# A change to a kernel

A Trainium2 kernel in raw Bass. Each change is traced through the code before it is run; then its result is given, and at the end why.

## The inputs

From the reference program:

~~~python
kernel_name = 'mk_rec_standalone_d1_rec_r8_88d6e7'
~~~

The reference program's inputs, by name, type and shape:

~~~text
r_visual: float32 [2048, 256]
r_user_id: int32 [2048]
r_hour: int32 [2048]
r_scale: float32 [2048, 1]
r_gender: int32 [2048]
r_age: int32 [2048]
r_attribute: int32 [2048]
L0_rec_user_emb: float32 [125000, 64]
L0_rec_hour_emb: float32 [24, 64]
L0_rec_gender_emb: float32 [2, 64]
L0_rec_age_emb: float32 [8, 64]
L0_rec_attr_emb: float32 [40, 64]
L0_rec_visu_w: float32 [64, 256]
L0_rec_visu_b: float32 [64]
L0_rec_fm_w: float32 [2, 125074]
L0_rec_fm_b: float32 [2]
L0_rec_w1: float32 [512, 384]
L0_rec_b1: float32 [512]
L0_rec_w2: float32 [512, 512]
L0_rec_b2: float32 [512]
L0_rec_w3: float32 [2, 512]
L0_rec_b3: float32 [2]
~~~

## The kernel

This version passes the check below. Parts that the changes do not touch are left out, as marked.

~~~python
import concourse.bass as bass
from concourse import mybir
from contextlib import ExitStack
P = 128
ROWS = 2048
GROUP = 256
TILES_PER_GROUP = GROUP // P
GROUPS = ROWS // GROUP
TILES = ROWS // P
EMB = 64
VIS = 256
HIDDEN = 512
HALF = HIDDEN // 2
KT = HIDDEN // P
FIELD_SIZES = (24, 2, 8, 40)
LOOKUP = sum(FIELD_SIZES)
BIAS_ROWS = 2
ROWS_A = LOOKUP + BIAS_ROWS
ROWS_B = LOOKUP - FIELD_SIZES[0]
USERS = 125000
VOCAB = USERS + LOOKUP
FM_COLS = 2 * EMB + 4
TAIL = TILES - 2 * TILES_PER_GROUP
ALONE = TILES - 2
FOLD_COLS = 2 * P
EARLY_COLS = FOLD_COLS + 3
VISW_COLS = 2 * EMB + 1
ADDED_TILES = 2
def rec_program(nc, visual, user_ids, lookup_inputs, scale_cols, user_emb, fm_user, hidden1_w, fold_w,
                early_in_dram, visu_w, identity, bias1, lookup_tables, w2, out_rows, out):
    fp32 = mybir.dt.float32
    fp32r = mybir.dt.float32r
    bf16 = mybir.dt.bfloat16
    i32 = mybir.dt.int32
    ALU = mybir.AluOpType
    ACT = mybir.ActivationFunctionType
    AX = mybir.AxisListType.X
    ctx = ExitStack()
    with ctx:
        def sb(name, shape, dt=fp32):
            return ctx.enter_context(nc.sbuf_tensor(name, shape, dt))
        def pb(name, shape, dt=fp32):
            return ctx.enter_context(nc.psum_tensor(name, shape, dt))
        def sem(name):
            return ctx.enter_context(nc.semaphore(name))
        def r(ap):
            return ap.bitcast(fp32r)
        ids = sb("ids", [P, TILES], i32)
        lookup_in = sb("lookup_in", [P, GROUPS, 2, GROUP], i32)
# ... lines 50 to 63 left out
        tab = sb("tab", [ROWS_A, FM_COLS])
        w2_raw = sb("w2_raw", [P, KT, HIDDEN])
        out_b = sb("out_b", [P, 3, HIDDEN])
        b2_b = out_b[:, 0, :]
        w3_b = out_b[:, 1:3, :]
        warm = sb("warm", [P, HIDDEN], bf16)
        visw_both = sb("visw_both", [P, 2, P])
        visw_lo = visw_both[:, :, 0:EMB]
        visw_hi = visw_both[:, :, EMB:P]
        w1_hi = sb("w1_hi", [P, HIDDEN])
        w1_lo = sb("w1_lo", [P, HIDDEN])
        w2_hi = sb("w2_hi", [P, KT, HIDDEN])
        w2_lo = sb("w2_lo", [P, KT, HIDDEN])
# ... lines 77 to 96 left out
        h_hi = sb("h_hi", [P, 2, KT, GROUP])
# ... lines 98 to 105 left out
        sum_sq = sb("sum_sq", [P, TILES])
        user_norm = sb("user_norm", [P, TILES])
        scale2 = sb("scale2", [P, TILES])
        norms = sb("norms", [P, 4, TILES])
        base_lin = sb("base_lin", [P, TILES, 2])
        base = sb("base", [P, TILES, 2])
        hidden2 = sb("hidden2", [P, ADDED_TILES, HIDDEN])
        dot_sink = sb("dot_sink", [P, 4, 2, HIDDEN])
        mlp = sb("mlp", [P, TILES, 2])
        half_dots = sb("half_dots", [P, 2])
        last_base = sb("last_base", [P, 2])
        logits = sb("logits", [P, ALONE, 2])
        top = sb("top", [P, ALONE])
# ... lines 119 to 128 left out
        ps_l2 = [pb(f"ps_l2_{j}", [P, HIDDEN]) for j in range(4)]
# ... lines 130 to 136 left out
        lookups_in = [sem(f"lookups_in{g}") for g in range(GROUPS)]
        visual_in = [sem(f"visual_in{g}") for g in range(GROUPS)]
        w1_in = sem("w1_in")
        w2_in = [sem(f"w2_in{k}") for k in range(KT)]
        out_rows_in = sem("out_rows_in")
        scale_c_in = sem("scale_c_in")
        user_in = [sem(f"user_in{g}") for g in range(GROUPS)]
        fm_rows_in = sem("fm_rows_in")
        out_done = sem("out_done")
        dve_step = sem("dve_step")
        act_step = sem("act_step")
        emb_idx_ready = sem("emb_idx_ready")
        fm_idx_ready = sem("fm_idx_ready")
        tables_tanh = sem("tables_tanh")
# ... lines 151 to 155 left out
        w2_hi_done = [sem(f"w2_hi_done{k}") for k in range(KT)]
        w2_lo_done = [sem(f"w2_lo_done{k}") for k in range(KT)]
        tab_hi_done = sem("tab_hi_done")
        tab_lo_done = sem("tab_lo_done")
        warm_zeroed = sem("warm_zeroed")
        bias_zeroed = sem("bias_zeroed")
        fold_marked = sem("fold_marked")
        fold_seeded = sem("fold_seeded")
        dots_done = sem("dots_done")
        scale_rounded = sem("scale_rounded")
        scale_merged = sem("scale_merged")
        hots_ready = sem("hots_ready")
        plain_ready = sem("plain_ready")
# ... lines 169 to 188 left out
        l2_seeded = sem("l2_seeded")
# ... lines 190 to 204 left out
        def tiles(g):
            return slice(g * TILES_PER_GROUP, (g + 1) * TILES_PER_GROUP)
        def codes(g):
            return lookup_in[:, g, 0, :]
        def scales(g):
            return lookup_in[:, g, 1, :].bitcast(fp32)
        def fold_bank(half):
            return (ps_fm, ps_l2[2])[half][:, 0:HALF]
        def xa_bank(g):
            return ps_xa
        def inputs_of(g):
            return xa_bank(g)[:, GROUP:2 * GROUP]
        def first_bank(m):
            return ps_h[m][:, 0, :] if m < 2 else ps_fm[:, (m - 2) * GROUP:(m - 1) * GROUP]
        def first_part(n):
            return (ps_h[n][:, 0, :], slice(n, n + 1)) if n < 2 else (ps_fm[:], slice(2, 4))
        def last_half(half):
            return ps_l2[(3, 0)[half]][:, half * HALF:(half + 1) * HALF]
        block = ctx.enter_context(nc.Block())
        @block.sync
        def _(sp):
            def group_in(g):
                sp.dma_start(vis_in[:, g], visual[:, g]).then_inc(visual_in[g], 16)
                sp.dma_start(lookup_in[:, g], lookup_inputs[:, g]).then_inc(lookups_in[g], 16)
            def w2_chunk(k):
                sp.dma_start(w2_raw[:, k, :], w2[:, k, :]).then_inc(w2_in[k], 16)
            sp.dma_start(ids[:], user_ids).then_inc(ids_in, 16)
            sp.dma_start(early[:], early_in_dram).then_inc(early_in, 16)
            sp.dma_start(fold_w_sb[:], fold_w).then_inc(fold_in, 16)
            sp.dma_start(visw_in[:], visu_w).then_inc(visw_in_done, 16)
            group_in(0)
            sp.dma_start(w1_raw[:], hidden1_w).then_inc(w1_in, 16)
            sp.dma_start(ident[:], identity).then_inc(ident_in, 16)
            sp.dma_start(vis_in[:, 1], visual[:, 1]).then_inc(visual_in[1], 16)
            w2_chunk(0)
            w2_chunk(1)
            w2_chunk(2)
            w2_chunk(3)
            sp.dma_start(lookup_in[:, 1], lookup_inputs[:, 1]).then_inc(lookups_in[1], 16)
            sp.dma_start(tab[:, 0:2 * EMB + 2], lookup_tables).then_inc(tab_in, 16)
            sp.dma_start(scale_c[:], scale_cols).then_inc(scale_c_in, 16)
            sp.dma_start(out_b[:], out_rows.rearrange("(a j) n -> a j n", a=1)
                         .to_broadcast([P, 3, HIDDEN])).then_inc(out_rows_in, 16)
            for g in range(2, GROUPS):
                group_in(g)
            sp.wait_ge(probs_done, 3)
            sp.dma_start(out, probs[:]).then_inc(out_done, 16)
            sp.wait_ge(out_done, 16)
        @block.gpsimd
        def _(pool):
            def gather_users(lo, hi):
                for t in range(lo, hi):
                    nc.gpsimd.indirect_dma_start(
                        out=user_rows[:, t, :], out_offset=None, in_=user_emb,
                        in_offset=bass.IndirectOffsetOnAxis(ap=emb_idx[:, t:t + 1], axis=0),
                    ).then_inc(user_in[t // TILES_PER_GROUP], 16)
            nc.gpsimd.memset(fold_bias[:], 0.0).then_inc(bias_zeroed, 1)
            pool.wait_ge(emb_idx_ready, 1)
            gather_users(0, 4)
            pool.wait_ge(w2_in[KT - 1], 16)
            gather_users(4, TILES)
            pool.wait_ge(fm_idx_ready, 1)
            for t in range(TILES):
                nc.gpsimd.indirect_dma_start(
                    out=fm_rows[:, t, :], out_offset=None, in_=fm_user,
                    in_offset=bass.IndirectOffsetOnAxis(ap=fm_idx[:, t:t + 1], axis=0),
                ).then_inc(fm_rows_in, 16)
            for g in range(GROUPS):
                pool.wait_ge(user_in[g], 16 * TILES_PER_GROUP)
            pool.wait_ge(fm_taken, GROUPS - 2)
            nc.gpsimd.tensor_tensor(out=fm_total[:, 0:TAIL, :], in0=fm_sum[:, 0:TAIL, :],
                                    in1=user_rows[:, 0:TAIL, :], op=ALU.add).then_inc(totals_ready, 1)
            pool.wait_ge(totals_ready, 1)
            nc.gpsimd.tensor_tensor(out=fm_sq[:, 0:TAIL, :], in0=fm_total[:, 0:TAIL, :],
                                    in1=fm_total[:, 0:TAIL, :], op=ALU.mult).then_inc(squares_ready, 1)
            for g in range(GROUPS - 2, GROUPS):
                pool.wait_ge(fm_taken, g + 1)
                nc.gpsimd.tensor_tensor(out=fm_total[:, tiles(g), :], in0=fm_sum[:, tiles(g), :],
                                        in1=user_rows[:, tiles(g), :], op=ALU.add).then_inc(totals_ready, 1)
            both = lambda x: x.rearrange("p (t a) -> p t a", a=1).to_broadcast([P, ALONE, 2])
            pool.wait_ge(dots_done, ALONE)
            pool.wait_ge(base_done, 1)
            nc.gpsimd.tensor_tensor(out=logits[:], in0=mlp[:, 0:ALONE, :], in1=base[:, 0:ALONE, :],
                                    op=ALU.add).then_inc(early_logits, 1)
            pool.wait_ge(early_top, 1)
            nc.gpsimd.tensor_tensor(out=shifted[:], in0=logits[:], in1=both(top[:]),
                                    op=ALU.subtract).then_inc(logits_shifted, 1)
            pool.wait_ge(exp_done, 1)
            nc.gpsimd.tensor_tensor(out=denom[:, 0:ALONE], in0=expd[:, 0:ALONE, 0], in1=expd[:, 0:ALONE, 1],
                                    op=ALU.add).then_inc(early_sums, 1)
            pool.wait_ge(early_inv, 1)
            nc.gpsimd.tensor_tensor(out=probs[:, 0:ALONE, :], in0=expd[:, 0:ALONE, :], in1=both(inv[:, 0:ALONE]),
                                    op=ALU.mult).then_inc(probs_done, 1)
        @block.scalar
        def _(act):
            def round_scale(g, parity):
                act.wait_ge(lookups_in[g], 16)
                if g >= 2:
                    act.wait_ge(scale_merged, g - 1)
                nc.scalar.activation(scale_signed[:, parity, :].bitcast(fp32r), scales(g), ACT.Copy,
                                     scale=sign_of).then_inc(scale_rounded, 1)
            def visual_hi(g, parity):
                act.wait_ge(visual_in[g], 16)
                nc.scalar.activation(r(vis_hi[:, parity, :, :]), vis_in[:, g], ACT.Copy).then_inc(vis_hi_done, 1)
            def projection_rest(g):
                act.wait_ge(vis_ready, g + 1)
                if g >= 1:
                    act.wait_ge(vis_summed, g)
                nc.scalar.activation(vis_rest[EMB:P, :], xa_bank(g)[0:EMB, 0:GROUP],
                                     ACT.Copy).then_inc(vis_rest_done, 1)
            def inputs_hi(g, parity):
                act.wait_ge(xa_ready, g + 1)
                act.wait_ge(vis_summed, g + 1)
                nc.scalar.activation(r(xa_hi[:, parity, :]), inputs_of(g), ACT.Identity,
                                     bias=visb).then_inc(xa_hi_done, 1)
            def fm_scale(g, parity):
                act.wait_ge(fm_ready, g + 1)
                ps = ps_fm[:, 0:TILES_PER_GROUP * FM_COLS].rearrange("p (t c) -> p t c", c=FM_COLS)
                nc.scalar.activation(fm_small[:, tiles(g), :], ps[:, :, 2 * EMB:FM_COLS], ACT.Copy)
                for t in range(TILES_PER_GROUP):
                    tile = g * TILES_PER_GROUP + t
                    last = nc.scalar.activation(face_scaled[:, parity, t, :], ps[:, t, EMB:2 * EMB], ACT.Copy,
                                                scale=scale_c[:, tile:tile + 1])
                last.then_inc(fm_face_done, 1)
            def user_norms(g):
                act.wait_ge(user_in[g], 16 * TILES_PER_GROUP)
                for t in range(g * TILES_PER_GROUP, (g + 1) * TILES_PER_GROUP):
                    last = nc.scalar.activation(norm_out[:, t, :], user_rows[:, t, :], ACT.Square,
                                                accum_out=user_norm[:, t:t + 1])
                last.then_inc(user_norm_done, 1)
            def total_norms(g):
                act.wait_ge(totals_ready, g - (GROUPS - 2) + 2)
                for t in range(g * TILES_PER_GROUP, (g + 1) * TILES_PER_GROUP):
                    last = nc.scalar.activation(total_out[:, t - TAIL, :], fm_total[:, t, :], ACT.Square,
                                                accum_out=sum_sq[:, t:t + 1])
                last.then_inc(sum_sq_done, 1)
            def hidden_hi(g, parity, j):
                act.wait_ge(h_ready, (g - 1) * 2 + j + 1)
                nc.scalar.activation(r(h_hi[:, parity, 2 * j:2 * j + 2, :]), ps_h[j][:],
                                     ACT.Relu).then_inc(h_hi_done, 1)
            def first_hi(n):
                bank, ks = first_part(n)
                act.wait_ge(first_ready, n + 1)
                nc.scalar.activation(r(h_hi[:, 0, ks, :]).rearrange("p k r -> p (k r)"), bank,
                                     ACT.Relu).then_inc(first_hi_done, 1)
            def seed(tile):
                if tile >= 4:
                    act.wait_ge(dots_done, tile - 3)
                elif tile == 2:
                    act.wait_ge(fold_lo_done, 2)
                nc.scalar.activation(ps_l2[tile % 4][:], b2_b, ACT.Copy).then_inc(l2_seeded, 1)
            def fold_half_hi(half):
                act.wait_ge(fold_done, half + 1)
                hc = slice(half * HALF, (half + 1) * HALF)
                nc.scalar.activation(r(fold_hi[:, hc]), fold_bank(half), ACT.Copy).then_inc(fold_hi_done, 1)
            def w2_split(k):
                act.wait_ge(w2_in[k], 16)
                nc.scalar.activation(r(w2_hi[:, k, :]), w2_raw[:, k, :], ACT.Copy).then_inc(w2_hi_done[k], 1)
            act.wait_ge(bias_zeroed, 1)
            nc.scalar.dma_start(fold_bias[LOOKUP:LOOKUP + 1, :], bias1).then_inc(bias_in, 16)
            act.wait_ge(early_in, 16)
            nc.scalar.activation(fold_t[EMB:P, 0, :], fold_t[EMB:P, 0, :], ACT.Tanh)
            nc.scalar.activation(fold_t[:, 1, :], fold_t[:, 1, :], ACT.Tanh).then_inc(tables_tanh, 1)
            act.wait_ge(visw_in_done, 16)
            nc.scalar.activation(r(visw_hi), visw, ACT.Copy).then_inc(visw_hi_done, 1)
            fold_half_hi(0)
            visual_hi(0, 0)
            round_scale(0, 0)
            fold_half_hi(1)
            projection_rest(0)
            act.wait_ge(w1_in, 16)
            nc.scalar.activation(r(w1_hi[:]), w1_raw[:], ACT.Copy).then_inc(w1_hi_done, 1)
            inputs_hi(0, 0)
            visual_hi(1, 1)
            first_hi(0)
            w2_split(0)
            first_hi(1)
            w2_split(1)
            first_hi(2)
            w2_split(2)
            w2_split(3)
            projection_rest(1)
            round_scale(1, 1)
            inputs_hi(1, 1)
            visual_hi(2, 0)
            act.wait_ge(tab_in, 16)
            nc.scalar.activation(tab[:, EMB:2 * EMB], tab[:, EMB:2 * EMB], ACT.Tanh).then_inc(act_step, 1)
            act.wait_ge(act_step, 1)
            nc.scalar.activation(norm_sink[:, 0, :], tab[:, 0:EMB], ACT.Square,
                                 accum_out=tab[:, 2 * EMB + 2:2 * EMB + 3])
            nc.scalar.activation(norm_sink[:, 1, :], tab[:, EMB:2 * EMB], ACT.Square,
                                 accum_out=tab[:, 2 * EMB + 3:2 * EMB + 4]).then_inc(act_step, 1)
            act.wait_ge(act_step, 2)
            nc.scalar.activation(r(tab_hi[:]), tab[:], ACT.Copy).then_inc(tab_hi_done, 1)
            act.wait_ge(out_rows_in, 16)
            seed(2)
            seed(3)
# ... lines 402 to 404 left out
            round_scale(2, 0)
            act.wait_ge(scale_c_in, 16)
            fm_scale(0, 0)
            seed(4)
# ... lines 409 to 439 left out
        def _(dve):
            linked = [0]
            def link(ins):
                linked[0] += 1
                ins.then_inc(dve_step, 1)
                dve.wait_ge(dve_step, linked[0])
            def merge_scale(g, parity):
                dve.wait_ge(scale_rounded, g + 1)
                nc.vector.scalar_tensor_tensor(out=scale_part[:, parity, :], in0=scales(g), scalar=rest_of,
                                               in1=scale_signed[:, parity, :], op0=ALU.mult,
                                               op1=ALU.add).then_inc(scale_merged, 1)
            def plain_hot(g, parity):
                nc.vector.tensor_scalar(r(hot[:, parity, :]), codes(g)[0:ROWS_A, :], code_of[0:ROWS_A, :], None,
                                        ALU.is_equal).then_inc(plain_ready, 1)
            def scaled_hot(g, parity):
                dve.wait_ge(scale_merged, g + 1)
                nc.vector.scalar_tensor_tensor(out=r(hot_scaled[:, parity, :]), in0=codes(g), scalar=code_of,
                                               in1=scale_part[:, parity, :], op0=ALU.is_equal,
                                               op1=ALU.mult).then_inc(hots_ready, 1)
            def make_hots(g, parity):
                merge_scale(g, parity)
                plain_hot(g, parity)
                scaled_hot(g, parity)
            def visual_lo(g, parity):
                dve.wait_ge(vis_hi_done, g + 1)
                nc.vector.tensor_tensor(r(vis_lo[:, parity, :, :]), vis_in[:, g], vis_hi[:, parity, :, :],
                                        ALU.subtract).then_inc(vis_lo_done, 1)
            def sum_projection(g):
                dve.wait_ge(vis_rest_done, g + 1)
                nc.vector.tensor_tensor(out=inputs_of(g)[EMB:P, :], in0=xa_bank(g)[EMB:P, 0:GROUP],
                                        in1=vis_rest[EMB:P, :], op=ALU.add).then_inc(vis_summed, 1)
            def inputs_lo(g, parity):
                dve.wait_ge(xa_hi_done, g + 1)
                nc.vector.scalar_tensor_tensor(out=r(xa_lo[:, parity, :]), in0=inputs_of(g), scalar=visb,
                                               in1=xa_hi[:, parity, :], op0=ALU.add,
                                               op1=ALU.subtract).then_inc(xa_lo_done, 1)
            def hidden_lo(g, parity, j):
                dve.wait_ge(h_hi_done, (g - 1) * 2 + j + 1)
                nc.vector.scalar_tensor_tensor(out=r(h_lo[:, parity, 2 * j:2 * j + 2, :]), in0=ps_h[j][:],
                                               scalar=0.0, in1=h_hi[:, parity, 2 * j:2 * j + 2, :],
                                               op0=ALU.max, op1=ALU.subtract).then_inc(h_lo_done, 1)
            def first_lo(n):
                bank, ks = first_part(n)
                dve.wait_ge(first_hi_done, n + 1)
                nc.vector.scalar_tensor_tensor(out=r(h_lo[:, 0, ks, :]).rearrange("p k r -> p (k r)"), in0=bank,
                                               scalar=0.0, in1=h_hi[:, 0, ks, :].rearrange("p k r -> p (k r)"),
                                               op0=ALU.max, op1=ALU.subtract).then_inc(first_lo_done, 1)
            def fm_take(g, parity):
                dve.wait_ge(fm_face_done, g + 1)
                ps = ps_fm[:, 0:TILES_PER_GROUP * FM_COLS].rearrange("p (t c) -> p t c", c=FM_COLS)
                nc.vector.tensor_tensor(out=fm_sum[:, tiles(g), :], in0=ps[:, :, 0:EMB],
                                        in1=face_scaled[:, parity, :, :], op=ALU.add).then_inc(fm_taken, 1)
            def output_dots(tile):
                dve.wait_ge(l2_ready, tile + 1)
                rows = ps_l2[tile % 4][:]
                if tile < ADDED_TILES:
                    link(nc.vector.tensor_tensor(out=hidden2[:, tile, :], in0=rows, in1=b2_b, op=ALU.add))
                    rows = hidden2[:, tile, :]
                for j in range(2):
                    last = nc.vector.scalar_tensor_tensor(
                        out=dot_sink[:, tile % 4, j, :], in0=rows, scalar=0.0, in1=w3_b[:, j, :],
                        op0=ALU.max, op1=ALU.mult, accum_out=mlp[:, tile, j:j + 1])
                last.then_inc(dots_done, 1)
            def fold_half_lo(half):
                dve.wait_ge(fold_hi_done, half + 1)
                hc = slice(half * HALF, (half + 1) * HALF)
                nc.vector.tensor_tensor(r(fold_lo[:, hc]), fold_bank(half), fold_hi[:, hc],
                                        ALU.subtract).then_inc(fold_lo_done, 1)
            def w2_rest(k):
                dve.wait_ge(w2_hi_done[k], 1)
                nc.vector.tensor_tensor(r(w2_lo[:, k, :]), w2_raw[:, k, :], w2_hi[:, k, :],
                                        ALU.subtract).then_inc(w2_lo_done[k], 1)
            nc.vector.memset(warm[:], 0.0).then_inc(warm_zeroed, 1)
            dve.wait_ge(ids_in, 16)
            for n, (size, idx, ready) in enumerate(((USERS, emb_idx, emb_idx_ready), (VOCAB, fm_idx, fm_idx_ready))):
                link(nc.vector.tensor_scalar(id_neg[:, n, :], ids[:], 0.0, float(size), ALU.is_lt, ALU.mult))
                link(nc.vector.tensor_tensor(id_wrap[:, n, :], id_neg[:, n, :], ids[:], ALU.add))
                nc.vector.tensor_scalar(idx[:], id_wrap[:, n, :], 0.0, float(size - 1), ALU.max,
                                        ALU.min).then_inc(ready, 1)
            dve.wait_ge(fold_marked, 1)
            dve.wait_ge(bias_in, 16)
            for half in range(2):
                nc.vector.tensor_copy(out=fold_bank(half),
                                      in_=fold_bias[:, half * HALF:(half + 1) * HALF]).then_inc(fold_seeded, 1)
            dve.wait_ge(visw_hi_done, 1)
            nc.vector.tensor_tensor(r(visw_lo), visw, visw_hi,
                                    ALU.subtract).then_inc(visw_lo_done, 1)
            fold_half_lo(0)
            visual_lo(0, 0)
            merge_scale(0, 0)
            scaled_hot(0, 0)
            fold_half_lo(1)
            sum_projection(0)
            dve.wait_ge(w1_hi_done, 1)
            nc.vector.tensor_tensor(r(w1_lo[:]), w1_raw[:], w1_hi[:], ALU.subtract).then_inc(w1_lo_done, 1)
            inputs_lo(0, 0)
            visual_lo(1, 1)
            first_lo(0)
            first_lo(1)
            w2_rest(0)
            first_lo(2)
            w2_rest(1)
            w2_rest(2)
            w2_rest(3)
            sum_projection(1)
            plain_hot(0, 0)
            make_hots(1, 1)
            inputs_lo(1, 1)
            visual_lo(2, 0)
            dve.wait_ge(tab_hi_done, 1)
            nc.vector.tensor_tensor(r(tab_lo[:]), tab[:], tab_hi[:], ALU.subtract).then_inc(tab_lo_done, 1)
            dve.wait_ge(out_rows_in, 16)
            output_dots(0)
# ... lines 553 to 597 left out
            def alone_shift(n, added):
                link(nc.vector.scalar_tensor_tensor(out=negated[:, n, :], in0=mlp[:, ALONE + n, :], scalar=-1.0,
                                                    in1=added, op0=ALU.mult, op1=ALU.subtract))
                nc.vector.tensor_tensor(lowest[:, n:n + 1], negated[:, n, 0:1], negated[:, n, 1:2],
                                        ALU.min).then_inc(alone_low, 1)
            def alone_probs(n):
                dve.wait_ge(alone_exp, n + 1)
                link(nc.vector.reciprocal(inv[:, ALONE + n:ALONE + n + 1], denom[:, ALONE + n:ALONE + n + 1]))
                nc.vector.tensor_scalar(probs[:, ALONE + n, :], expd[:, ALONE + n, :],
                                        inv[:, ALONE + n:ALONE + n + 1], None,
                                        ALU.mult).then_inc(probs_done, 1)
# ... lines 609 to 613 left out
            for half in range(2):
                hc = slice(half * HALF, (half + 1) * HALF)
                if half:
# ... lines 617 to 619 left out
                    link(nc.vector.tensor_tensor(last_base[:], base[:, TILES - 1, :], half_dots[:], ALU.add))
                dve.wait_ge(l2_ready, TILES - 1 + half + 1)
                for j in range(2):
                    last = nc.vector.scalar_tensor_tensor(
# ... lines 624 to 632 left out
        def _(pe):
            def project(g, parity):
                passes = [(x, k) for x in (vis_hi, vis_lo) for k in range(2)]
                for n, (x, k) in enumerate(passes):
                    if n == 0:
                        pe.wait_ge(vis_hi_done, g + 1)
                    elif n == 2:
                        pe.wait_ge(vis_lo_done, g + 1)
                    last = nc.tensor.matmul(xa_bank(g)[:, 0:GROUP], r(visw_both[:, k, :]), r(x[:, parity, k, :]),
                                            start=(n == 0), stop=(n == len(passes) - 1))
                last.then_inc(vis_ready, 1)
            def transpose_users(g):
                pe.wait_ge(user_in[g], 16 * TILES_PER_GROUP)
                pe.wait_ge(vis_rest_done, g + 1)
                for t in range(TILES_PER_GROUP):
                    last = nc.tensor.matmul(inputs_of(g)[0:EMB, t * P:(t + 1) * P],
                                            user_rows[:, g * TILES_PER_GROUP + t, :], ident[:],
                                            start=True, stop=True, is_transpose=True)
                last.then_inc(xa_ready, 1)
            def layer1_tables(m, parity, start=True):
                o = ps_h[m // 2][:, m % 2, :]
                mc = slice(m * P, (m + 1) * P)
                nc.tensor.matmul(o, r(fold_hi[:, mc]), r(hot_scaled[:, parity, :]), start=start, stop=False)
                nc.tensor.matmul(o, r(fold_lo[0:ROWS_A, mc]), r(hot_scaled[0:ROWS_A, parity, :]),
                                 start=False, stop=False)
            def layer1_hi(m, parity):
                o = ps_h[m // 2][:, m % 2, :]
                mc = slice(m * P, (m + 1) * P)
                nc.tensor.matmul(o, r(w1_hi[:, mc]), r(xa_hi[:, parity, :]), start=False, stop=False)
                nc.tensor.matmul(o, r(w1_lo[:, mc]), r(xa_hi[:, parity, :]), start=False, stop=False)
            def layer1_lo(m, parity, stop=True):
                last = nc.tensor.matmul(ps_h[m // 2][:, m % 2, :], r(w1_hi[:, m * P:(m + 1) * P]),
                                        r(xa_lo[:, parity, :]), start=False, stop=stop)
                if m % 2 == 1:
                    last.then_inc(h_ready, 1)
            def layer1(g, parity):
                pe.wait_ge(hots_ready, g + 1)
                pe.wait_ge(xa_lo_done, g + 1)
                for m in range(KT):
                    layer1_tables(m, parity)
                    layer1_hi(m, parity)
                    layer1_lo(m, parity)
            def lookups(g, parity):
                pe.wait_ge(plain_ready, g + 1)
                if g >= 1:
                    pe.wait_ge(fm_taken, g)
                for t in range(TILES_PER_GROUP):
                    o = ps_fm[:, t * FM_COLS:(t + 1) * FM_COLS]
                    h = r(hot[:, parity, t * P:(t + 1) * P])
                    nc.tensor.matmul(o, h, r(tab_hi[:]), start=True, stop=False)
                    last = nc.tensor.matmul(o, h, r(tab_lo[:]), start=False, stop=True)
                last.then_inc(fm_ready, 1)
            def layer2(g, parity, t, users=None):
                tile = 2 * g + t
                if tile >= ADDED_TILES:
                    pe.wait_ge(l2_seeded, tile - ADDED_TILES + 1)
                o = ps_l2[tile % 4][:]
                tc = slice(t * P, (t + 1) * P)
                for k in range(KT):
                    if t == 0 and k % 2 == 0:
                        pe.wait_ge(h_lo_done, (g - 1) * 2 + k // 2 + 1)
                    hi = r(h_hi[:, parity, k, tc])
                    nc.tensor.matmul(o, hi, r(w2_hi[:, k, :]), start=(k == 0 and tile < ADDED_TILES), stop=False,
                                     skip_group_check=True)
                    nc.tensor.matmul(o, hi, r(w2_lo[:, k, :]), start=False, stop=False, skip_group_check=True)
                    last = nc.tensor.matmul(o, r(h_lo[:, parity, k, tc]), r(w2_hi[:, k, :]), start=False,
                                            stop=(k == KT - 1), skip_group_check=True)
                    if k == 0 and users is not None:
                        transpose_users(users)
                last.then_inc(l2_ready, 1)
            def first_layer2():
                for k in range(KT):
                    pe.wait_ge(first_lo_done, min(k, 2) + 1)
                    pe.wait_ge(w2_hi_done[k], 1)
                    for t in range(TILES_PER_GROUP):
                        tc = slice(t * P, (t + 1) * P)
                        nc.tensor.matmul(ps_l2[t][:], r(h_hi[:, 0, k, tc]), r(w2_hi[:, k, :]), start=(k == 0),
                                         stop=False)
                        nc.tensor.matmul(ps_l2[t][:], r(h_lo[:, 0, k, tc]), r(w2_hi[:, k, :]), start=False,
                                         stop=False)
                for k in range(KT):
                    pe.wait_ge(w2_lo_done[k], 1)
                    for t in range(TILES_PER_GROUP):
                        last = nc.tensor.matmul(ps_l2[t][:], r(h_hi[:, 0, k, t * P:(t + 1) * P]), r(w2_lo[:, k, :]),
                                                start=False, stop=(k == KT - 1))
                        if k == KT - 1:
                            last.then_inc(l2_ready, 1)
                    if k == 0:
                        transpose_users(1)
            def last_layer2(half):
                pe.wait_ge(l2_seeded, TILES - ADDED_TILES + half)
                hc = slice(half * HALF, (half + 1) * HALF)
                tc = slice(P, 2 * P)
                o = last_half(half)
                for k in range(KT):
                    hi = r(h_hi[:, 1, k, tc])
                    nc.tensor.matmul(o, hi, r(w2_hi[:, k, hc]), start=False, stop=False, skip_group_check=True)
                    nc.tensor.matmul(o, hi, r(w2_lo[:, k, hc]), start=False, stop=False, skip_group_check=True)
                    last = nc.tensor.matmul(o, r(h_lo[:, 1, k, tc]), r(w2_hi[:, k, hc]), start=False,
                                            stop=(k == KT - 1), skip_group_check=True)
                last.then_inc(l2_ready, 1)
            def keep_warm(count, bank):
                for _ in range(count):
                    last = nc.tensor.matmul(bank, warm[:, 0:P], warm[:], start=True, stop=True)
                return last
            pe.wait_ge(warm_zeroed, 1)
            keep_warm(1, ps_fm[:])
            keep_warm(1, ps_l2[2][:]).then_inc(fold_marked, 1)
            keep_warm(8, ps_l2[3][:])
            pe.wait_ge(fold_seeded, 2)
            pe.wait_ge(tables_tanh, 1)
            pe.wait_ge(fold_in, 16)
            for half in range(2):
                hc = slice(half * HALF, (half + 1) * HALF)
                for n in range(2):
                    last = nc.tensor.matmul(fold_bank(half), fold_t[:, n, :], fold_w_sb[:, n, hc], start=False,
                                            stop=(n == 1), skip_group_check=True)
                last.then_inc(fold_done, 1)
            keep_warm(3, ps_l2[0][:])
            pe.wait_ge(visw_lo_done, 1)
            project(0, 0)
            keep_warm(2, ps_l2[0][:])
            pe.wait_ge(hots_ready, 1)
            for m in range(KT):
                pe.wait_ge(fold_lo_done, m // 2 + 1)
                nc.tensor.matmul(first_bank(m), r(fold_hi[:, m * P:(m + 1) * P]), r(hot_scaled[:, 0, :]),
                                 start=(m < 3), stop=False)
                nc.tensor.matmul(first_bank(m), r(fold_lo[0:ROWS_A, m * P:(m + 1) * P]),
                                 r(hot_scaled[0:ROWS_A, 0, :]), start=False, stop=False)
            pe.wait_ge(ident_in, 16)
            transpose_users(0)
            keep_warm(2, ps_l2[0][:])
            pe.wait_ge(w1_lo_done, 1)
            pe.wait_ge(xa_hi_done, 1)
            for m in range(2):
                nc.tensor.matmul(first_bank(m), r(w1_hi[:, m * P:(m + 1) * P]), r(xa_hi[:, 0, :]), start=False,
                                 stop=False)
                nc.tensor.matmul(first_bank(m), r(w1_lo[:, m * P:(m + 1) * P]), r(xa_hi[:, 0, :]), start=False,
                                 stop=False)
            pe.wait_ge(xa_lo_done, 1)
            for m in range(KT):
                if m >= 2:
# ... lines 775 to 785 left out
            project(2, 0)
            pe.wait_ge(tab_lo_done, 1)
            lookups(0, 0)
            for g in range(1, GROUPS - 2):
# ... lines 790 to 804 left out
def kernel(r_visual, r_user_id, r_hour, r_scale, r_gender, r_age, r_attribute, L0_rec_user_emb,
# ... lines 806 to 823 left out
    lookup_inputs = np.stack([code_rows.reshape(P, GROUPS, GROUP),
                              scale_rows.view(np.int32).reshape(P, GROUPS, GROUP)], axis=2)
# ... lines 826 to 838 left out
    lookup_tables = np.zeros((ROWS_A, 2 * EMB + 2), f32)
# ... lines 840 to 850 left out
    visu_w = np.asarray(L0_rec_visu_w).T.reshape(2, P, EMB).transpose(1, 0, 2).reshape(P, -1)
    visu_b = np.concatenate([np.zeros(EMB, f32), np.asarray(L0_rec_visu_b)])[:, None]
    arrays = {
# ... lines 854 to 859 left out
        "hidden1_w": np.concatenate([user_w, vis_w]),
        "fold_w": fold_w,
        "early_in_dram": np.concatenate([fold_tables.reshape(P, -1), consts], axis=1),
        "visu_w": np.concatenate([visu_w, visu_b], axis=1),
        "identity": np.eye(P, dtype=f32),
        "bias1": np.asarray(L0_rec_b1)[None, :],
        "lookup_tables": lookup_tables,
        "w2": np.asarray(L0_rec_w2).T.reshape(KT, P, HIDDEN).transpose(1, 0, 2),
        "out_rows": np.concatenate([np.asarray(L0_rec_b2)[None, :], L0_rec_w3]),
    }
    arrays = {name: np.ascontiguousarray(a) for name, a in arrays.items()}
    nc = bacc.Bacc("TRN2", target_bir_lowering=False, num_devices=1)
    aps = [nc.dram_tensor(name, a.shape, mybir.dt.from_np(a.dtype), kind="ExternalInput").ap()
           for name, a in arrays.items()]
    out = nc.dram_tensor("out", (P, TILES, 2), mybir.dt.float32, kind="ExternalOutput").ap()
# ... lines 875 to 878 left out
~~~

## The check

Each version is built for the chip and then run in the instruction-level simulator with its race detector on. The run must end, and the outputs must be finite and agree with the reference within bounds. A version can fail by a data race, a semaphore race, a deadlock, NaN or inf, wrong values, a read of memory that it has not written, or a refusal by the build. The simulator fills memory that was never written with NaN and refuses most reads of bytes that still belong to an earlier tile.

## Change 1, to the kernel above

~~~diff
--- before.py
+++ after.py
@@ -25,9 +25,9 @@
 FOLD_COLS = 2 * P
 EARLY_COLS = FOLD_COLS + 3
 VISW_COLS = 2 * EMB + 1
-ADDED_TILES = 2
+FIRST_TILES = 2
 def rec_program(nc, visual, user_ids, lookup_inputs, scale_cols, user_emb, fm_user, hidden1_w, fold_w,
-                early_in_dram, visu_w, identity, bias1, lookup_tables, w2, out_rows, out):
+                early_in_dram, visu_w, identity, bias1, bias2, lookup_tables, w2, out_rows, out):
     fp32 = mybir.dt.float32
     fp32r = mybir.dt.float32r
     bf16 = mybir.dt.bfloat16
@@ -67,6 +67,8 @@
         b2_b = out_b[:, 0, :]
         w3_b = out_b[:, 1:3, :]
         warm = sb("warm", [P, HIDDEN], bf16)
+        seed_bias = sb("seed_bias", [P, HIDDEN])
+        seed_ones = sb("seed_ones", [P, P])
         visw_both = sb("visw_both", [P, 2, P])
         visw_lo = visw_both[:, :, 0:EMB]
         visw_hi = visw_both[:, :, EMB:P]
@@ -109,7 +111,6 @@
         norms = sb("norms", [P, 4, TILES])
         base_lin = sb("base_lin", [P, TILES, 2])
         base = sb("base", [P, TILES, 2])
-        hidden2 = sb("hidden2", [P, ADDED_TILES, HIDDEN])
         dot_sink = sb("dot_sink", [P, 4, 2, HIDDEN])
         mlp = sb("mlp", [P, TILES, 2])
         half_dots = sb("half_dots", [P, 2])
@@ -141,6 +142,7 @@
         out_rows_in = sem("out_rows_in")
         scale_c_in = sem("scale_c_in")
         user_in = [sem(f"user_in{g}") for g in range(GROUPS)]
+        first_users_in = sem("first_users_in")
         fm_rows_in = sem("fm_rows_in")
         out_done = sem("out_done")
         dve_step = sem("dve_step")
@@ -159,6 +161,8 @@
         tab_lo_done = sem("tab_lo_done")
         warm_zeroed = sem("warm_zeroed")
         bias_zeroed = sem("bias_zeroed")
+        seed_bias_in = sem("seed_bias_in")
+        ones_ready = sem("ones_ready")
         fold_marked = sem("fold_marked")
         fold_seeded = sem("fold_seeded")
         dots_done = sem("dots_done")
@@ -218,6 +222,12 @@
             return ps_h[m][:, 0, :] if m < 2 else ps_fm[:, (m - 2) * GROUP:(m - 1) * GROUP]
         def first_part(n):
             return (ps_h[n][:, 0, :], slice(n, n + 1)) if n < 2 else (ps_fm[:], slice(2, 4))
+        def users_landed(engine, g):
+            if g == 0:
+                engine.wait_ge(first_users_in, 16)
+                engine.wait_ge(user_in[0], 16)
+            else:
+                engine.wait_ge(user_in[g], 16 * TILES_PER_GROUP)
         def last_half(half):
             return ps_l2[(3, 0)[half]][:, half * HALF:(half + 1) * HALF]
         block = ctx.enter_context(nc.Block())
@@ -236,11 +246,12 @@
             sp.dma_start(w1_raw[:], hidden1_w).then_inc(w1_in, 16)
             sp.dma_start(ident[:], identity).then_inc(ident_in, 16)
             sp.dma_start(vis_in[:, 1], visual[:, 1]).then_inc(visual_in[1], 16)
+            sp.dma_start(lookup_in[:, 1], lookup_inputs[:, 1]).then_inc(lookups_in[1], 16)
+            sp.wait_ge(first_users_in, 16)
             w2_chunk(0)
             w2_chunk(1)
             w2_chunk(2)
             w2_chunk(3)
-            sp.dma_start(lookup_in[:, 1], lookup_inputs[:, 1]).then_inc(lookups_in[1], 16)
             sp.dma_start(tab[:, 0:2 * EMB + 2], lookup_tables).then_inc(tab_in, 16)
             sp.dma_start(scale_c[:], scale_cols).then_inc(scale_c_in, 16)
             sp.dma_start(out_b[:], out_rows.rearrange("(a j) n -> a j n", a=1)
@@ -257,8 +268,9 @@
                     nc.gpsimd.indirect_dma_start(
                         out=user_rows[:, t, :], out_offset=None, in_=user_emb,
                         in_offset=bass.IndirectOffsetOnAxis(ap=emb_idx[:, t:t + 1], axis=0),
-                    ).then_inc(user_in[t // TILES_PER_GROUP], 16)
+                    ).then_inc(first_users_in if t == 0 else user_in[t // TILES_PER_GROUP], 16)
             nc.gpsimd.memset(fold_bias[:], 0.0).then_inc(bias_zeroed, 1)
+            nc.gpsimd.memset(seed_bias[:], 0.0).then_inc(bias_zeroed, 1)
             pool.wait_ge(emb_idx_ready, 1)
             gather_users(0, 4)
             pool.wait_ge(w2_in[KT - 1], 16)
@@ -270,7 +282,7 @@
                     in_offset=bass.IndirectOffsetOnAxis(ap=fm_idx[:, t:t + 1], axis=0),
                 ).then_inc(fm_rows_in, 16)
             for g in range(GROUPS):
-                pool.wait_ge(user_in[g], 16 * TILES_PER_GROUP)
+                users_landed(pool, g)
             pool.wait_ge(fm_taken, GROUPS - 2)
             nc.gpsimd.tensor_tensor(out=fm_total[:, 0:TAIL, :], in0=fm_sum[:, 0:TAIL, :],
                                     in1=user_rows[:, 0:TAIL, :], op=ALU.add).then_inc(totals_ready, 1)
@@ -327,7 +339,7 @@
                                                 scale=scale_c[:, tile:tile + 1])
                 last.then_inc(fm_face_done, 1)
             def user_norms(g):
-                act.wait_ge(user_in[g], 16 * TILES_PER_GROUP)
+                users_landed(act, g)
                 for t in range(g * TILES_PER_GROUP, (g + 1) * TILES_PER_GROUP):
                     last = nc.scalar.activation(norm_out[:, t, :], user_rows[:, t, :], ACT.Square,
                                                 accum_out=user_norm[:, t:t + 1])
@@ -362,20 +374,23 @@
                 nc.scalar.activation(r(w2_hi[:, k, :]), w2_raw[:, k, :], ACT.Copy).then_inc(w2_hi_done[k], 1)
             act.wait_ge(bias_zeroed, 1)
             nc.scalar.dma_start(fold_bias[LOOKUP:LOOKUP + 1, :], bias1).then_inc(bias_in, 16)
+            act.wait_ge(bias_zeroed, 2)
+            nc.scalar.dma_start(seed_bias[0:1, :], bias2).then_inc(seed_bias_in, 16)
             act.wait_ge(early_in, 16)
             nc.scalar.activation(fold_t[EMB:P, 0, :], fold_t[EMB:P, 0, :], ACT.Tanh)
             nc.scalar.activation(fold_t[:, 1, :], fold_t[:, 1, :], ACT.Tanh).then_inc(tables_tanh, 1)
             act.wait_ge(visw_in_done, 16)
             nc.scalar.activation(r(visw_hi), visw, ACT.Copy).then_inc(visw_hi_done, 1)
-            fold_half_hi(0)
             visual_hi(0, 0)
             round_scale(0, 0)
+            fold_half_hi(0)
             fold_half_hi(1)
             projection_rest(0)
             act.wait_ge(w1_in, 16)
             nc.scalar.activation(r(w1_hi[:]), w1_raw[:], ACT.Copy).then_inc(w1_hi_done, 1)
             inputs_hi(0, 0)
             visual_hi(1, 1)
+            round_scale(1, 1)
             first_hi(0)
             w2_split(0)
             first_hi(1)
@@ -384,7 +399,6 @@
             w2_split(2)
             w2_split(3)
             projection_rest(1)
-            round_scale(1, 1)
             inputs_hi(1, 1)
             visual_hi(2, 0)
             act.wait_ge(tab_in, 16)
@@ -492,9 +506,6 @@
             def output_dots(tile):
                 dve.wait_ge(l2_ready, tile + 1)
                 rows = ps_l2[tile % 4][:]
-                if tile < ADDED_TILES:
-                    link(nc.vector.tensor_tensor(out=hidden2[:, tile, :], in0=rows, in1=b2_b, op=ALU.add))
-                    rows = hidden2[:, tile, :]
                 for j in range(2):
                     last = nc.vector.scalar_tensor_tensor(
                         out=dot_sink[:, tile % 4, j, :], in0=rows, scalar=0.0, in1=w3_b[:, j, :],
@@ -510,6 +521,8 @@
                 nc.vector.tensor_tensor(r(w2_lo[:, k, :]), w2_raw[:, k, :], w2_hi[:, k, :],
                                         ALU.subtract).then_inc(w2_lo_done[k], 1)
             nc.vector.memset(warm[:], 0.0).then_inc(warm_zeroed, 1)
+            link(nc.vector.memset(seed_ones[:], 0.0))
+            nc.vector.memset(seed_ones[0:1, :], 1.0).then_inc(ones_ready, 1)
             dve.wait_ge(ids_in, 16)
             for n, (size, idx, ready) in enumerate(((USERS, emb_idx, emb_idx_ready), (VOCAB, fm_idx, fm_idx_ready))):
                 link(nc.vector.tensor_scalar(id_neg[:, n, :], ids[:], 0.0, float(size), ALU.is_lt, ALU.mult))
@@ -524,10 +537,10 @@
             dve.wait_ge(visw_hi_done, 1)
             nc.vector.tensor_tensor(r(visw_lo), visw, visw_hi,
                                     ALU.subtract).then_inc(visw_lo_done, 1)
-            fold_half_lo(0)
             visual_lo(0, 0)
             merge_scale(0, 0)
             scaled_hot(0, 0)
+            fold_half_lo(0)
             fold_half_lo(1)
             sum_projection(0)
             dve.wait_ge(w1_hi_done, 1)
@@ -542,8 +555,8 @@
             w2_rest(2)
             w2_rest(3)
             sum_projection(1)
+            make_hots(1, 1)
             plain_hot(0, 0)
-            make_hots(1, 1)
             inputs_lo(1, 1)
             visual_lo(2, 0)
             dve.wait_ge(tab_hi_done, 1)
@@ -642,7 +655,7 @@
                                             start=(n == 0), stop=(n == len(passes) - 1))
                 last.then_inc(vis_ready, 1)
             def transpose_users(g):
-                pe.wait_ge(user_in[g], 16 * TILES_PER_GROUP)
+                users_landed(pe, g)
                 pe.wait_ge(vis_rest_done, g + 1)
                 for t in range(TILES_PER_GROUP):
                     last = nc.tensor.matmul(inputs_of(g)[0:EMB, t * P:(t + 1) * P],
@@ -684,16 +697,15 @@
                 last.then_inc(fm_ready, 1)
             def layer2(g, parity, t, users=None):
                 tile = 2 * g + t
-                if tile >= ADDED_TILES:
-                    pe.wait_ge(l2_seeded, tile - ADDED_TILES + 1)
+                if tile >= FIRST_TILES:
+                    pe.wait_ge(l2_seeded, tile - FIRST_TILES + 1)
                 o = ps_l2[tile % 4][:]
                 tc = slice(t * P, (t + 1) * P)
                 for k in range(KT):
                     if t == 0 and k % 2 == 0:
                         pe.wait_ge(h_lo_done, (g - 1) * 2 + k // 2 + 1)
                     hi = r(h_hi[:, parity, k, tc])
-                    nc.tensor.matmul(o, hi, r(w2_hi[:, k, :]), start=(k == 0 and tile < ADDED_TILES), stop=False,
-                                     skip_group_check=True)
+                    nc.tensor.matmul(o, hi, r(w2_hi[:, k, :]), start=False, stop=False, skip_group_check=True)
                     nc.tensor.matmul(o, hi, r(w2_lo[:, k, :]), start=False, stop=False, skip_group_check=True)
                     last = nc.tensor.matmul(o, r(h_lo[:, parity, k, tc]), r(w2_hi[:, k, :]), start=False,
                                             stop=(k == KT - 1), skip_group_check=True)
@@ -706,21 +718,21 @@
                     pe.wait_ge(w2_hi_done[k], 1)
                     for t in range(TILES_PER_GROUP):
                         tc = slice(t * P, (t + 1) * P)
-                        nc.tensor.matmul(ps_l2[t][:], r(h_hi[:, 0, k, tc]), r(w2_hi[:, k, :]), start=(k == 0),
-                                         stop=False)
+                        nc.tensor.matmul(ps_l2[t][:], r(h_hi[:, 0, k, tc]), r(w2_hi[:, k, :]), start=False,
+                                         stop=False, skip_group_check=True)
                         nc.tensor.matmul(ps_l2[t][:], r(h_lo[:, 0, k, tc]), r(w2_hi[:, k, :]), start=False,
-                                         stop=False)
+                                         stop=False, skip_group_check=True)
                 for k in range(KT):
                     pe.wait_ge(w2_lo_done[k], 1)
                     for t in range(TILES_PER_GROUP):
                         last = nc.tensor.matmul(ps_l2[t][:], r(h_hi[:, 0, k, t * P:(t + 1) * P]), r(w2_lo[:, k, :]),
-                                                start=False, stop=(k == KT - 1))
+                                                start=False, stop=(k == KT - 1), skip_group_check=True)
                         if k == KT - 1:
                             last.then_inc(l2_ready, 1)
                     if k == 0:
                         transpose_users(1)
             def last_layer2(half):
-                pe.wait_ge(l2_seeded, TILES - ADDED_TILES + half)
+                pe.wait_ge(l2_seeded, TILES - FIRST_TILES + half)
                 hc = slice(half * HALF, (half + 1) * HALF)
                 tc = slice(P, 2 * P)
                 o = last_half(half)
@@ -738,7 +750,12 @@
             pe.wait_ge(warm_zeroed, 1)
             keep_warm(1, ps_fm[:])
             keep_warm(1, ps_l2[2][:]).then_inc(fold_marked, 1)
-            keep_warm(8, ps_l2[3][:])
+            keep_warm(3, ps_l2[3][:])
+            pe.wait_ge(ones_ready, 1)
+            pe.wait_ge(seed_bias_in, 16)
+            for t in range(FIRST_TILES):
+                nc.tensor.matmul(ps_l2[t][:], seed_ones[:], seed_bias[:], start=True, stop=True)
+            keep_warm(1, ps_l2[3][:])
             pe.wait_ge(fold_seeded, 2)
             pe.wait_ge(tables_tanh, 1)
             pe.wait_ge(fold_in, 16)
@@ -748,10 +765,10 @@
                     last = nc.tensor.matmul(fold_bank(half), fold_t[:, n, :], fold_w_sb[:, n, hc], start=False,
                                             stop=(n == 1), skip_group_check=True)
                 last.then_inc(fold_done, 1)
-            keep_warm(3, ps_l2[0][:])
+            keep_warm(3, ps_l2[3][:])
             pe.wait_ge(visw_lo_done, 1)
             project(0, 0)
-            keep_warm(2, ps_l2[0][:])
+            keep_warm(2, ps_l2[3][:])
             pe.wait_ge(hots_ready, 1)
             for m in range(KT):
                 pe.wait_ge(fold_lo_done, m // 2 + 1)
@@ -761,7 +778,7 @@
                                  r(hot_scaled[0:ROWS_A, 0, :]), start=False, stop=False)
             pe.wait_ge(ident_in, 16)
             transpose_users(0)
-            keep_warm(2, ps_l2[0][:])
+            keep_warm(2, ps_l2[3][:])
             pe.wait_ge(w1_lo_done, 1)
             pe.wait_ge(xa_hi_done, 1)
             for m in range(2):
@@ -863,6 +880,7 @@
         "visu_w": np.concatenate([visu_w, visu_b], axis=1),
         "identity": np.eye(P, dtype=f32),
         "bias1": np.asarray(L0_rec_b1)[None, :],
+        "bias2": np.asarray(L0_rec_b2)[None, :],
         "lookup_tables": lookup_tables,
         "w2": np.asarray(L0_rec_w2).T.reshape(KT, P, HIDDEN).transpose(1, 0, 2),
         "out_rows": np.concatenate([np.asarray(L0_rec_b2)[None, :], L0_rec_w3]),
~~~

### Trace

1. Hunks in order.
 - `ADDED_TILES` becomes `FIRST_TILES`; parameter `bias2` is added.
 - SBUF: `seed_bias` [P,512] and `seed_ones` [P,128] are added, `hidden2` is dropped.
 - Semaphores `first_users_in`, `seed_bias_in`, `ones_ready` are added, with the helper `users_landed`.
 - Sync queue: `lookup_in[:, 1]` moves ahead of the w2 chunks; a wait on `first_users_in` is added before them.
 - Pool: the gather of tile 0 increments `first_users_in`; a second memset increments `bias_zeroed`; the group wait goes through `users_landed`.
 - ScalarE: `user_norms` uses the helper; a DMA into `seed_bias[0:1]` is added; `fold_half_hi(0)` moves after `round_scale(0, 0)`; `round_scale(1, 1)` moves before `first_hi(0)`.
 - VectorE: the `hidden2` add goes; two `seed_ones` memsets are added; `fold_half_lo(0)` moves later; `make_hots(1, 1)` and `plain_hot(0, 0)` swap.
 - TensorE: two seed matmuls into `ps_l2[0]` and `ps_l2[1]`; `first_layer2` no longer starts its groups; the warm-up matmuls move from `ps_l2[0]` to `ps_l2[3]`.
 - Host: `bias2` enters `arrays`.

2. Space and operands. SBUF per partition: +2048 +512 −4096 bytes, a decrease. The seed matmul takes fp32 `seed_ones` [128,128] and `seed_bias` [128,512] into 512 fp32 columns, exactly one bank. The fold matmuls already use plain fp32 operands, so the operand types are not new. `bias2` stands between `bias1` and `lookup_tables` in both the signature and the dict. The call itself is left out.

3. Who writes `seed_bias` and `seed_ones` before the PE read? Pool runs `memset(seed_bias[:], 0.0).then_inc(bias_zeroed, 1)`. ScalarE waits `bias_zeroed` 2, then issues the DMA into row 0, which brings `seed_bias_in` to 16; PE waits for 16. On VectorE the first memset is linked (`dve_step` 1 waited for), then row 0 becomes 1.0 and `ones_ready` is 1; PE waits for that. All 128 rows of both operands are written, and the product gives b2 on every output row.

4. Can `bias_zeroed >= 1` be met by the wrong memset? Both increments come from Pool, whose queue the Trainium skill (PSUM page) calls strict FIFO, so value 1 is the `fold_bias` memset, and the increment sits on the memset itself. The original bias DMA therefore follows the zeroing of its own buffer.

5. Does the seed survive until `first_layer2`? The seed matmul has `start=True`, so it overwrites all 512 columns and sets their written bits. Later printed PE writes before `first_layer2` go to `ps_l2[2]` (fold half 1), `ps_l2[3]` (3+1+3+2+2 warm-ups), `ps_fm`, `ps_xa` and `ps_h`. None touches banks 0 or 1. Then k=0, t=0 accumulates onto set bits: b2 + h·w2. Lines 775 to 785 are left out and may contain PE work; the printed lines show no clear of these banks. Every matmul in `first_layer2` carries `skip_group_check=True`, so the closed seed group does not obstruct them.

6. Do tiles 2 and 3 still accumulate on their ScalarE seeds? `ps_l2[2]` got a full-width `start=True` warm-up, and `ps_l2[3]` several. Their bits are set on all columns, and ScalarE writes leave bits alone. Is `seed(3)` ordered after the extra warm-ups into `ps_l2[3]`? `seed(3)` has no wait of its own, but ScalarE ran `first_hi(0)` earlier, waiting `first_ready` 1. That increment itself is in left-out lines, but `projection_rest(1)`, also earlier on ScalarE, waits `vis_ready` 2, which a printed `project` only reaches on its second call, after `project(0, 0)`. The last warm-up is in the first-group code just before `w1_lo_done`; `first_ready` must follow the layer-1 accumulation printed below it. Matmuls complete in order, which closes the bank.

7. `output_dots(0)` reads `ps_l2[0]` directly: `in0` in PSUM, `in1=w3_b` in SBUF, one PSUM input only. The b2 add is now in the bank. Does `seed(4)` overwrite the bank too soon? It waits `dots_done` 1, raised by the second dot, after both reads. The removed `link` took its increment and wait together, and `linked[0]` recounts itself.

8. Gathers. t=0 raises `first_users_in` to 16, t=1 raises `user_in[0]` to 16, t=2 and 3 raise `user_in[1]` to 32. `users_landed` waits 16 and 16 for group 0 and 32 for the others. Printed consumers (Pool, `user_norms`, `transpose_users`) all use the helper. A direct wait in left-out code cannot be examined.

9. Does the new sync wait form a cycle? The chain is: w2 chunks ← `first_users_in` ← Pool gather 0 ← `emb_idx_ready` ← VectorE index code ← `ids_in`, the first sync DMA. Pool's own wait on `w2_in[3]` stands after `gather_users(0, 4)`. Everything ScalarE needs before `w2_split(0)`, including `lookups_in[1]`, is issued ahead of the wait. No cycle.

10. Reordering of the fold. PE raises `fold_done` 1 and 2 after `tables_tanh`, `fold_in`, `fold_seeded`. ScalarE then runs both fold halves; VectorE needs `vis_hi_done` 1 and `scale_rounded` 1, both now raised before ScalarE waits on `fold_done`. PE waits `visw_lo_done`, `vis_lo_done` 1, `hots_ready` 1, then `fold_lo_done` 1 for m=0,1 and 2 for m=2,3. Before m=2 overwrites `ps_fm`, `fold_lo_done` 2 implies half 0 is read. PE `fold_seeded` precedes none of the moved items, so all waits can be met.

11. The swap on `plain_ready`. Formerly value 1 meant group 0; now `make_hots(1, 1)` gives value 1 and `plain_hot(0, 0)` gives 2. `lookups(0, 0)` waits only `plain_ready` 1 and reads `hot[:, 0, :]`. Can it read unwritten data? Before it, PE does `project(2, 0)`, waiting `vis_lo_done` 3, and `pe.wait_ge(tab_lo_done, 1)`. VectorE issues `visual_lo(2, 0)` and the `tab_lo` subtract after `plain_hot(0, 0)`. VectorE is strict FIFO, so `tab_lo_done` 1 comes after group 0's hot is complete. `lookups(1, 1)` waits 2, which exceeds group 1's own increment.

12. Is the value ambiguous for the semaphore check? All `plain_ready` increments are from VectorE in program order, so each value names one instruction, only a different one. Later values 3 and up match their groups again. `scale_rounded`, `scale_merged` and `hots_ready` still run 0, 1, 2. `plain_hot(1, 1)` follows `merge_scale(1, 1)`, hence `lookups_in[1]`; group 0's codes are covered by the earlier `merge_scale(0, 0)`.

13. Weighing. No fault is followed to a failure in the printed lines. The riskiest new access is `lookups(0, 0)` reading `hot[:, 0, :]` under a wait that group 1 now satisfies; `pe.wait_ge(tab_lo_done, 1)` closes it. Next is the seed in `ps_l2[0:2]`, kept by moving the warm-ups to bank 3. Left-out lines carry the remaining risk. The forecast is that the version will pass.

Verdict before the run: it passes the check (chance of passing: 85 in 100).

### Result

The version passed the check. It also gave the right result on a Trainium2 chip.

## Why change 1 passed

A near version failed with a semaphore race:

~~~text
SemaphoreRace: SP (I-63) waits for semaphore $130 user_in0 >= 16, which can be met by Pool (I-92) (incremented it to 16) and also by Pool (I-95) (incremented it to 32): on hardware the wait may pass after either.
~~~

From that version to this one:

~~~diff
--- before.py
+++ after.py
@@ -143,4 +143,5 @@
         scale_c_in = sem("scale_c_in")
         user_in = [sem(f"user_in{g}") for g in range(GROUPS)]
+        first_users_in = sem("first_users_in")
         fm_rows_in = sem("fm_rows_in")
         out_done = sem("out_done")
@@ -222,4 +223,10 @@
         def first_part(n):
             return (ps_h[n][:, 0, :], slice(n, n + 1)) if n < 2 else (ps_fm[:], slice(2, 4))
+        def users_landed(engine, g):
+            if g == 0:
+                engine.wait_ge(first_users_in, 16)
+                engine.wait_ge(user_in[0], 16)
+            else:
+                engine.wait_ge(user_in[g], 16 * TILES_PER_GROUP)
         def last_half(half):
             return ps_l2[(3, 0)[half]][:, half * HALF:(half + 1) * HALF]
@@ -241,5 +248,5 @@
             sp.dma_start(vis_in[:, 1], visual[:, 1]).then_inc(visual_in[1], 16)
             sp.dma_start(lookup_in[:, 1], lookup_inputs[:, 1]).then_inc(lookups_in[1], 16)
-            sp.wait_ge(user_in[0], 16)
+            sp.wait_ge(first_users_in, 16)
             w2_chunk(0)
             w2_chunk(1)
@@ -262,5 +269,5 @@
                         out=user_rows[:, t, :], out_offset=None, in_=user_emb,
                         in_offset=bass.IndirectOffsetOnAxis(ap=emb_idx[:, t:t + 1], axis=0),
-                    ).then_inc(user_in[t // TILES_PER_GROUP], 16)
+                    ).then_inc(first_users_in if t == 0 else user_in[t // TILES_PER_GROUP], 16)
             nc.gpsimd.memset(fold_bias[:], 0.0).then_inc(bias_zeroed, 1)
             nc.gpsimd.memset(seed_bias[:], 0.0).then_inc(bias_zeroed, 1)
@@ -276,5 +283,5 @@
                 ).then_inc(fm_rows_in, 16)
             for g in range(GROUPS):
-                pool.wait_ge(user_in[g], 16 * TILES_PER_GROUP)
+                users_landed(pool, g)
             pool.wait_ge(fm_taken, GROUPS - 2)
             nc.gpsimd.tensor_tensor(out=fm_total[:, 0:TAIL, :], in0=fm_sum[:, 0:TAIL, :],
@@ -333,5 +340,5 @@
                 last.then_inc(fm_face_done, 1)
             def user_norms(g):
-                act.wait_ge(user_in[g], 16 * TILES_PER_GROUP)
+                users_landed(act, g)
                 for t in range(g * TILES_PER_GROUP, (g + 1) * TILES_PER_GROUP):
                     last = nc.scalar.activation(norm_out[:, t, :], user_rows[:, t, :], ACT.Square,
@@ -649,5 +656,5 @@
                 last.then_inc(vis_ready, 1)
             def transpose_users(g):
-                pe.wait_ge(user_in[g], 16 * TILES_PER_GROUP)
+                users_landed(pe, g)
                 pe.wait_ge(vis_rest_done, g + 1)
                 for t in range(TILES_PER_GROUP):
~~~

The riskiest place is the new wait on the sync queue, which holds back the w2 chunks until the first gather has landed. Two gathers serve group 0. In the near version both raised `user_in[0]`, and `sp.wait_ge(user_in[0], 16)` could be met by Pool I-92 (to 16) or I-95 (to 32), as the message says. That is a race because either increment can meet the wait, and the other one is ordered neither after the wait nor after the increment that meets it: Pool issues both gathers with no wait between them. The Trainium skill's DMA page gives the hardware ground: with two DMAs in flight on one semaphore, the count can fill before the earlier one has landed.

Here the increment `first_users_in if t == 0 else user_in[t // TILES_PER_GROUP]` leaves one producer on each group-0 semaphore, 16 each. SP waits `first_users_in` 16. `users_landed` waits 16 on both for group 0, so the printed readers (Pool, `user_norms`, `transpose_users`) still wait for both gathers. Other groups wait 32, the full count.

The kernel before the change waited on `user_in[0]` only for 32, in the printed lines, which one gather cannot reach.

The SP wait guards no bytes that the w2 loads read; harm to data from the near version on a chip is unlikely, and was not run.

The trace in hindsight. The forecast was right. Step 8 decided it with its counts: 16 on `first_users_in`, 16 on `user_in[0]`, and both waited on. It never asked whether the SP wait at 16 has a single producer, the point the near version failed on; step 9 tested that wait only for a cycle.

Step 10 is false in "PE `fold_seeded` precedes none of the moved items": the moved `fold_half_hi(0)` waits `fold_done` 1, which PE raises only after `pe.wait_ge(fold_seeded, 2)`. The ordering still has no cycle.

Step 5 miscounts the later writes to `ps_l2[3]`: `keep_warm(3, ps_l2[3][:])` stands before the seed matmuls, so 1+3+2+2 warm-ups follow them. None of these touches banks 0 or 1, so its conclusion holds.

Steps 5 and 6 rested on left-out lines for bank use and `first_ready`, and step 8 for unseen waits. The pass settles these for the simulator; the chip run gave the right result.

To carry over. When a change adds a wait for part of a semaphore's total, check that the outstanding DMAs can meet it in only one way; if not, one cure, used here, is to give the DMA waited for its own semaphore and have every reader of both DMAs' data wait on both.
